# Pairing of the first panel's retained-tile transposes with its sum_t groups on the tensor engine

A Trainium2 kernel in raw Bass, reviewed for correctness before it was run.

## The reference

~~~python
import numpy as np
import jax
import jax.numpy as jnp
def _softmax(x, axis=-1):
    return jax.nn.softmax(x, axis=axis)
def _gelu(x):
    return jax.nn.gelu(x, approximate=True)
def _silu(x):
    return jax.nn.silu(x)
def _sigmoid(x):
    return jax.nn.sigmoid(x)
def _layernorm(x, axis=-1, eps=1e-05):
    m = jnp.mean(x, axis=axis, keepdims=True)
    v = jnp.var(x, axis=axis, keepdims=True)
    return (x - m) / jnp.sqrt(v + eps)
def _scatter_add(tgt, idx, src, axis=0):
    return tgt.at[idx].add(src)
def _segment_sum(src, seg, n):
    return jax.ops.segment_sum(src, seg, n)
kernel_name = 'mk_adj_preln_d1_adj_r2_b00a43'
def setup_inputs(seed: int=0):
    np.random.seed(seed)
    _w = jnp.asarray
    def _rec_inputs():
        import jax
        import jax.numpy as jnp
        _gk = jax.random.key(seed)
        x = 0.0001732 + 1 * jax.random.normal(jax.random.fold_in(_gk, 1), (5120, 64), jnp.float32)
        _a = jax.random.bernoulli(jax.random.fold_in(_gk, 2), 0.00078125, (5120, 5120))
        _af = _a.astype(jnp.float32)
        _af = _af * jax.random.uniform(jax.random.fold_in(_gk, 3), (5120, 5120), jnp.float32, 0.05, 0.02)
        adj = _af
        return (x, adj)
    x, adj = _rec_inputs()
    def _L0_gnn_setup():
        import jax, jax.numpy as jnp
        import numpy as np
        N_USERS = 2048
        N_ITEMS = 3072
        EMB = 64
        LN_EPS = 1e-05
        key = jax.random.key(seed)
        ks = jax.random.split(key, 10)
        N = N_USERS + N_ITEMS
        ego = jax.random.normal(ks[0], (N, EMB), jnp.float32)
        adj = (jax.random.uniform(ks[1], (N, N), jnp.float32) < 0.01).astype(jnp.float32) * 0.02
        xav = float(np.sqrt(6.0 / (EMB + EMB)))
        W_u = jax.random.uniform(ks[2], (EMB, EMB), jnp.float32, -xav, xav)
        W_i = jax.random.uniform(ks[3], (EMB, EMB), jnp.float32, -xav, xav)
        diag_u = jax.random.uniform(ks[4], (N_USERS,), jnp.float32, 0.99, 1.01)
        diag_i = jax.random.uniform(ks[5], (N_ITEMS,), jnp.float32, 0.99, 1.01)
        par_u = jax.random.uniform(ks[6], (2,), jnp.float32, 0.0, 0.99)
        par_i = jax.random.uniform(ks[7], (2,), jnp.float32, 0.0, 0.99)
        ln_gamma = jnp.ones((EMB,), jnp.float32)
        ln_beta = jnp.zeros((EMB,), jnp.float32)
        return {'ego_embeddings': ego, 'adj': adj, 'W_u': W_u, 'diag_u': diag_u, 'par_u': par_u, 'W_i': W_i, 'diag_i': diag_i, 'par_i': par_i, 'ln_gamma': ln_gamma, 'ln_beta': ln_beta}
    _L0_gnn_all = _L0_gnn_setup()
    _L0_gnn_in = {k: v for k, v in _L0_gnn_all.items() if k in ('W_u', 'diag_u', 'par_u', 'W_i', 'diag_i', 'par_i', 'ln_gamma', 'ln_beta')}
    del _L0_gnn_all
    return {'x': x, 'adj': adj, 'L0_gnn_W_u': _L0_gnn_in['W_u'], 'L0_gnn_diag_u': _L0_gnn_in['diag_u'], 'L0_gnn_par_u': _L0_gnn_in['par_u'], 'L0_gnn_W_i': _L0_gnn_in['W_i'], 'L0_gnn_diag_i': _L0_gnn_in['diag_i'], 'L0_gnn_par_i': _L0_gnn_in['par_i'], 'L0_gnn_ln_gamma': _L0_gnn_in['ln_gamma'], 'L0_gnn_ln_beta': _L0_gnn_in['ln_beta']}
def reference(x, adj, L0_gnn_W_u, L0_gnn_diag_u, L0_gnn_par_u, L0_gnn_W_i, L0_gnn_diag_i, L0_gnn_par_i, L0_gnn_ln_gamma, L0_gnn_ln_beta):
    import jax
    import jax.numpy as jnp
    def _L0_gnn_ref(ego_embeddings, adj, W_u, diag_u, par_u, W_i, diag_i, par_i, ln_gamma, ln_beta):
        import jax, jax.numpy as jnp
        import numpy as np
        N_USERS = 2048
        N_ITEMS = 3072
        EMB = 64
        LN_EPS = 1e-05
        nu = diag_u.shape[0]
        res = ego_embeddings
        ego_u = ego_embeddings[:nu]
        ego_i = ego_embeddings[nu:]
        u = par_u[0] * par_u[1] * (diag_u[:, None] * ego_u @ W_u) + ego_u
        i = par_i[0] * par_i[1] * (diag_i[:, None] * ego_i @ W_i) + ego_i
        e = jnp.concatenate([u, i], axis=0)
        h = adj @ (adj.T @ e)
        mu = jnp.mean(h, axis=-1, keepdims=True)
        var = jnp.var(h, axis=-1, keepdims=True)
        out = (h - mu) * jax.lax.rsqrt(var + LN_EPS) * ln_gamma + ln_beta + res
        return out
    h = jnp.maximum(_layernorm(x, axis=-1), 0.0)
    x = x + _L0_gnn_ref(h, adj, L0_gnn_W_u, L0_gnn_diag_u, L0_gnn_par_u, L0_gnn_W_i, L0_gnn_diag_i, L0_gnn_par_i, L0_gnn_ln_gamma, L0_gnn_ln_beta)
    return x
_drawn_inputs = setup_inputs
def setup_inputs(seed=0):
    import zlib
    import numpy as np
    out = dict(_drawn_inputs(seed))
    spreads = {'L0_gnn_ln_gamma': (1.0, 0.2), 'L0_gnn_ln_beta': (0.0, 0.1)}
    factors = {'L0_gnn_diag_u': 8.0, 'L0_gnn_W_i': 2.767, 'L0_gnn_diag_i': 8.0}
    for name, (base, spread) in spreads.items():
        noise = np.random.default_rng([zlib.crc32(name.encode()), seed]).standard_normal(out[name].shape)
        drawn = base * np.exp(spread * noise) if base else spread * noise
        out[name] = jnp.asarray(drawn.astype(out[name].dtype))
    for name, factor in factors.items():
        out[name] = (out[name] * factor).astype(out[name].dtype)
    return out
~~~

## The kernel before

This version passed the check below.

~~~python
import concourse.bass as bass
from concourse import mybir
from contextlib import ExitStack
def gnn_layer_kernel(nc, x, adj, W_u, diag_u, par_u, W_i, diag_i, par_i, gamma, beta, out):
    fp32 = mybir.dt.float32
    ALU = mybir.AluOpType
    ACT = mybir.ActivationFunctionType
    AX = mybir.AxisListType
    P = 128
    Q = 32
    NQ = P // Q
    N, D = x.shape
    BANK = 512
    ROWS = BANK
    GROUPS = N // ROWS
    PAIRS = GROUPS // 2
    RB = ROWS // P
    WIDTH = 2 * BANK
    PANELS = N // WIDTH
    BLOCKS = WIDTH // P
    SEG = WIDTH // NQ
    RETAINED = 5
    RPAIRS = RETAINED // 2
    SPAIRS = PAIRS - RPAIRS
    RING = 6
    HELD_BACK = RETAINED - 1
    HELD_TILES = BLOCKS // 2
    EARLY = 4
    FIRST_LAG = 3
    USER_GROUPS = diag_u.shape[0] // ROWS
    USER_PAIRS = USER_GROUPS // 2
    USER_BLOCKS = USER_GROUPS * RB
    ALL_BLOCKS = GROUPS * RB
    UB = 2 * RB
    EPS = 1e-5
    ctx = ExitStack()
    with ctx:
        def sb(name, shape, dt=fp32):
            return ctx.enter_context(nc.sbuf_tensor(name, shape, dt))
        def pb(name, shape, dt=fp32):
            return ctx.enter_context(nc.psum_tensor(name, shape, dt))
        def sem(name):
            return ctx.enter_context(nc.semaphore(name))
        panel = sb("panel", [P, GROUPS, RB * WIDTH])
        x_sb = sb("x_sb", [P, ALL_BLOCKS, D])
        e_sb = sb("e_sb", [P, ALL_BLOCKS, D])
        at_ring = sb("at_ring", [P, RING, 2, ROWS])
        tT_sb = sb("tT_sb", [D, WIDTH])
        t_blocks = sb("t_blocks", [P, BLOCKS, D])
        t_strided = sb("t_strided", [P, BLOCKS, D])
        ident = sb("ident", [P, P])
        w_blk = sb("w_blk", [P, 2, P])
        c_blk = sb("c_blk", [P, P])
        cg_blk = sb("cg_blk", [P, P])
        diag_sb = sb("diag_sb", [P, ALL_BLOCKS])
        par_sb = sb("par_sb", [P, 2, 2])
        par_product = sb("par_product", [P, 2, 1])
        gamma_sb = sb("gamma_sb", [P, D])
        beta_sb = sb("beta_sb", [P, D])
        eps_sb = sb("eps_sb", [P, 1])
        root_warm = sb("root_warm", [P, 1])
        stats = sb("stats", [P, 2 * PAIRS, 5, UB])
        h_ps = [pb(f"h_ps{k}", [P, BANK]) for k in range(PAIRS)]
        tT_ps = pb("tT_ps", [P, BANK])
        tr_ps = [pb(f"tr_ps{k}", [P, BANK]) for k in range(2)]
        x_in = [sem(f"x_in{u}") for u in range(PAIRS)]
        diag_in = sem("diag_in")
        affine_in = sem("affine_in")
        w_in = sem("w_in")
        w_zeroed = sem("w_zeroed")
        eps_ready = sem("eps_ready")
        ident_ready = sem("ident_ready")
        c_ready = sem("c_ready")
        centred = sem("centred")
        squared = sem("squared")
        summed = sem("summed")
        rooted = sem("rooted")
        normed = sem("normed")
        root_warmed = sem("root_warmed")
        ego_ready = sem("ego_ready")
        ego_turned = sem("ego_turned")
        egoT_ready = sem("egoT_ready")
        y_ready = sem("y_ready")
        res_summed = sem("res_summed")
        res_ready = sem("res_ready")
        e_ready = sem("e_ready")
        h_zeroed = sem("h_zeroed")
        natural_in = [sem(f"natural_in{g}") for g in range(GROUPS)]
        second_in = [sem(f"second_in{g}") for g in range(GROUPS)]
        t_summed = sem("t_summed")
        tr_filled = sem("tr_filled")
        tr_emptied = sem("tr_emptied")
        tT_ready = sem("tT_ready")
        t_turned = sem("t_turned")
        t_ready = sem("t_ready")
        at_filled = sem("at_filled")
        at_used = sem("at_used")
        h_summed = sem("h_summed")
        hT_ready = sem("hT_ready")
        h_turned = sem("h_turned")
        out_ready = sem("out_ready")
        last_out_ready = sem("last_out_ready")
        out_normed = sem("out_normed")
        out_scaled = sem("out_scaled")
        stored = sem("stored")
        vstep = sem("vstep")
        pstep = sem("pstep")
        def slot_natural(g):
            return panel[:, g, :].rearrange("p (r c) -> p r c", r=RB)
        def slot_columns(g, b):
            return slot_natural(g)[:, :, b * P:(b + 1) * P]
        def slots_second(k, b, halves):
            pair = panel[:, 2 * k + halves.start:2 * k + halves.stop, :].rearrange("p g (m c b) -> p (g m) c b", c=Q, b=BLOCKS)
            return pair[:, :, :, b]
        def work(g, k):
            return panel[:, g, k * BANK:(k + 1) * BANK]
        def rows64(ap):
            return ap.rearrange("p (n d) -> p n d", d=D)
        def by_group(bank):
            return bank[:, :].rearrange("p (r h d) -> p h r d", h=2, d=D)
        def per_row(ap):
            return ap.rearrange("p (n o) -> p n o", o=1).to_broadcast([P, UB, D])
        def per_column(ap):
            return ap.rearrange("p (o d) -> p o d", o=1).to_broadcast([P, UB, D])
        def unit(t, u):
            return t[:, u * UB:(u + 1) * UB, :]
        def load_natural(eng, g, p):
            src = adj[g * ROWS:(g + 1) * ROWS, bass.ds(p * WIDTH, WIDTH)]
            eng.dma_start(slot_natural(g), src.rearrange("(p r) c -> p r c", p=P)).then_inc(natural_in[g], 16)
        def load_second(eng, g, p, quadrants):
            for q in quadrants:
                src = adj[g * ROWS:(g + 1) * ROWS, bass.ds(p * WIDTH + q * SEG, SEG)]
                dst = panel[q * Q:(q + 1) * Q, g, :].rearrange("p (m c) -> p m c", c=SEG)
                eng.dma_start(dst, src.rearrange("(m p) c -> p m c", p=Q)).then_inc(second_in[g], 16)
        EGO_SLOT = GROUPS - 1
        OUT_SLOT = 0
        block = ctx.enter_context(nc.Block())
        @block.sync
        def _(sp):
            def load_x(u):
                src = x[u * 2 * ROWS:(u + 1) * 2 * ROWS, :].rearrange("(g p r) d -> p g (r d)", p=P, r=RB)
                dst = unit(x_sb, u).rearrange("p (g r) d -> p g (r d)", r=RB)
                sp.dma_start(dst, src).then_inc(x_in[u], 16)
            load_x(0)
            load_natural(sp, 0, 0)
            sp.wait_ge(w_zeroed, 1)
            for s, W in enumerate((W_u, W_i)):
                for half in range(2):
                    sp.dma_start(w_blk[half * D:(half + 1) * D, s, half * D:(half + 1) * D], W[:, :]).then_inc(w_in, 16)
            for u in range(1, PAIRS):
                load_x(u)
            for g in range(1, GROUPS):
                if g == EGO_SLOT:
                    sp.wait_ge(e_ready, PAIRS)
                load_natural(sp, g, 0)
            def second_half_of_queue(p):
                for g in range(RETAINED, GROUPS):
                    sp.wait_ge(t_summed, p * GROUPS + (g + 1))
                    load_second(sp, g, p, range(0, NQ // 2))
            with sp.Fori(0, PANELS - 1) as p:
                second_half_of_queue(p)
                for g in range(GROUPS):
                    if g < 2 * RPAIRS:
                        sp.wait_ge(h_summed, p * RPAIRS + (g // 2 + 1))
                    elif g < RETAINED:
                        sp.wait_ge(at_used, p * (SPAIRS * BLOCKS) + BLOCKS)
                    else:
                        sp.wait_ge(at_filled, p * (SPAIRS * BLOCKS) + (g // 2 - RPAIRS + 1) * BLOCKS)
                    load_natural(sp, g, p + 1)
            second_half_of_queue(PANELS - 1)
            for k in range(PAIRS):
                if k < PAIRS - 1:
                    sp.wait_ge(out_ready, k + 1)
                for half in range(2):
                    if k == PAIRS - 1:
                        sp.wait_ge(last_out_ready, half + 1)
                    g = 2 * k + half
                    dst = out[g * ROWS:(g + 1) * ROWS, :].rearrange("(p r) d -> p (r d)", p=P)
                    src = x_sb[:, g * RB:(g + 1) * RB, :].rearrange("p r d -> p (r d)")
                    sp.dma_start(dst, src).then_inc(stored, 16)
            sp.wait_ge(stored, 16 * 2 * PAIRS)
        @block.gpsimd
        def _(pool):
            pool.memset(w_blk[:, :, :], 0.0).then_inc(w_zeroed, 1)
            pool.memset(ident[:, :], 0.0).then_inc(pstep, 1)
            pool.wait_ge(pstep, 1)
            pool.affine_select(out=ident[:, :], in_=ident[:, :], compare_op=ALU.not_equal, fill=1.0,
                               base=0, pattern=[[-1, P]], channel_multiplier=1).then_inc(ident_ready, 1)
            for u in range(PAIRS):
                pool.wait_ge(ego_ready, u + 1)
                pool.tensor_tensor(unit(x_sb, u), unit(x_sb, u), unit(e_sb, u), ALU.add).then_inc(res_summed, 1)
            pool.wait_ge(affine_in, 16 * 2)
            for u in range(PAIRS):
                pool.wait_ge(res_summed, u + 1)
                pool.tensor_tensor(unit(x_sb, u), unit(x_sb, u), per_column(beta_sb[:, :]),
                                   ALU.add).then_inc(res_ready, 1)
            pool.memset(c_blk[:, :], 0.0).then_inc(pstep, 1)
            pool.wait_ge(pstep, 2)
            for half in range(2):
                pool.memset(c_blk[half * D:(half + 1) * D, half * D:(half + 1) * D], -1.0 / D).then_inc(pstep, 1)
            pool.wait_ge(pstep, 4)
            pool.wait_ge(ident_ready, 1)
            pool.tensor_tensor(c_blk[:, :], c_blk[:, :], ident[:, :], ALU.add).then_inc(pstep, 1)
            pool.wait_ge(pstep, 5)
            pool.tensor_tensor(cg_blk[:, :].rearrange("p (h d) -> p h d", h=2),
                               c_blk[:, :].rearrange("p (h d) -> p h d", h=2),
                               gamma_sb[:, :].rearrange("p (o d) -> p o d", o=1).to_broadcast([P, 2, D]),
                               ALU.mult).then_inc(c_ready, 1)
            for k in range(PAIRS - 1):
                c = rows64(work(OUT_SLOT, k % 2))
                pool.wait_ge(out_normed, 2 * k + 2)
                pool.tensor_tensor(c, c, per_column(gamma_sb[:, :]), ALU.mult).then_inc(out_scaled, 1)
                pool.wait_ge(out_scaled, k + 1)
                pool.tensor_tensor(unit(x_sb, k), unit(x_sb, k), c, ALU.add).then_inc(out_ready, 1)
        @block.scalar
        def _(act):
            for n, par in enumerate((par_u, par_i)):
                act.dma_start(par_sb[:, n, :], par.rearrange("(o n) -> o n", o=1).to_broadcast([P, 2])).then_inc(diag_in, 16)
            for blocks, diag in ((slice(0, USER_BLOCKS), diag_u), (slice(USER_BLOCKS, ALL_BLOCKS), diag_i)):
                act.dma_start(diag_sb[:, blocks].rearrange("p (g r) -> p g r", r=RB),
                              diag.rearrange("(g p r) -> p g r", p=P, r=RB)).then_inc(diag_in, 16)
            act.wait_ge(eps_ready, 1)
            nc.scalar.activation(root_warm[:, :], eps_sb[:, :], ACT.Sqrt).then_inc(root_warmed, 1)
            def squares(n):
                act.wait_ge(centred, n + 1)
                slot = EGO_SLOT if n < PAIRS else OUT_SLOT
                nc.scalar.activation(work(slot, 2 + n % 2), work(slot, n % 2), ACT.Square).then_inc(squared, 1)
            def root(n):
                act.wait_ge(summed, n + 1)
                nc.scalar.activation(stats[:, n, 3, :], stats[:, n, 2, :], ACT.Sqrt,
                                     bias=eps_sb[:, 0:1], scale=1.0 / D).then_inc(rooted, 1)
            def egoT_copy(u):
                act.wait_ge(ego_turned, u + 1)
                if u >= 2:
                    act.wait_ge(y_ready, u - 1)
                nc.scalar.activation(work(EGO_SLOT, 4 + u % 2), h_ps[u][:, :], ACT.Copy).then_inc(egoT_ready, 1)
            for u in range(PAIRS):
                squares(u)
                if u >= 2:
                    egoT_copy(u - 1)
                root(u)
                act.wait_ge(normed, u + 1)
                nc.scalar.activation(unit(e_sb, u), rows64(work(EGO_SLOT, u % 2)), ACT.Relu).then_inc(ego_ready, 1)
                if u == 0:
                    egoT_copy(0)
            egoT_copy(PAIRS - 1)
            for t, v in ((gamma_sb, gamma), (beta_sb, beta)):
                act.dma_start(t[:, :], v.rearrange("(o n) -> o n", o=1).to_broadcast([P, D])).then_inc(affine_in, 16)
            def slot_back(p, g, blocks=range(BLOCKS)):
                for b in blocks:
                    n = g * BLOCKS + b
                    act.wait_ge(tr_filled, p * (RETAINED * BLOCKS) + (n + 1))
                    src = tr_ps[n % 2][:, :].rearrange("c (r s p) -> c s p r", r=RB, s=RB)
                    dst = slot_columns(g, b).rearrange("c s (p r) -> c s p r", r=RB)
                    nc.scalar.activation(dst, src, ACT.Copy).then_inc(tr_emptied, 1)
            def load_second_half(p, g):
                act.wait_ge(t_summed, p * GROUPS + (g + 1))
                load_second(act, g, p, range(NQ // 2, NQ))
            with act.Fori(0, PANELS) as p:
                for g in range(HELD_BACK):
                    slot_back(p, g)
                slot_back(p, HELD_BACK, range(HELD_TILES))
                for g in range(RETAINED, GROUPS - 1):
                    load_second_half(p, g)
                act.wait_ge(t_summed, p * GROUPS + GROUPS)
                nc.scalar.activation(tT_sb[:, BANK:WIDTH], tT_ps[D:P, :], ACT.Copy).then_inc(tT_ready, 1)
                slot_back(p, HELD_BACK, range(HELD_TILES, BLOCKS))
                load_second_half(p, GROUPS - 1)
            def squares_h(k):
                n = PAIRS + k
                act.wait_ge(h_turned, k + 1)
                for half in range(2):
                    for r in range(RB):
                        j = half * RB + r
                        last = nc.scalar.activation(work(OUT_SLOT, 2)[:, j * D:(j + 1) * D],
                                                    by_group(tr_ps[k % 2])[:, half, r, :], ACT.Square,
                                                    accum_out=stats[:, n, 2, j:j + 1])
                last.then_inc(squared, 1)
                act.wait_ge(squared, n + 1)
                nc.scalar.activation(stats[:, n, 3, :], stats[:, n, 2, :], ACT.Sqrt,
                                     bias=eps_sb[:, 0:1], scale=1.0 / D).then_inc(rooted, 1)
            def hT_copy(k):
                if k < RPAIRS:
                    act.wait_ge(h_summed, (PANELS - 1) * RPAIRS + k + 1)
                else:
                    act.wait_ge(at_used, (PANELS - 1) * (SPAIRS * BLOCKS) + (k - RPAIRS + 1) * BLOCKS)
                if k >= 2:
                    act.wait_ge(h_turned, k - 1)
                nc.scalar.activation(work(OUT_SLOT, 4 + k % 2), h_ps[k][:, :], ACT.Copy).then_inc(hT_ready, 1)
            for k in range(PAIRS + 1):
                if k < PAIRS:
                    hT_copy(k)
                if 1 <= k < PAIRS:
                    squares_h(k - 1)
            n = 2 * PAIRS - 1
            act.wait_ge(h_turned, PAIRS)
            nc.scalar.activation(work(OUT_SLOT, 3).rearrange("p (h r d) -> p h r d", h=2, d=D),
                                 by_group(tr_ps[(PAIRS - 1) % 2]), ACT.Square).then_inc(squared, 1)
            act.wait_ge(summed, PAIRS + 1)
            nc.scalar.activation(stats[:, n, 3, :], stats[:, n, 2, :], ACT.Sqrt,
                                 bias=eps_sb[:, 0:1], scale=1.0 / D).then_inc(rooted, 1)
        @block.vector
        def _(dve):
            chain = [0]
            def link(ins):
                chain[0] += 1
                ins.then_inc(vstep, 1)
                dve.wait_ge(vstep, chain[0])
            nc.vector.memset(eps_sb[:, :], EPS).then_inc(eps_ready, 1)
            def centre(n, src, dst):
                link(nc.vector.reduce_sum(stats[:, n, 0, :], src, axis=AX.X))
                link(nc.vector.tensor_scalar(stats[:, n, 1, :], stats[:, n, 0, :], -1.0 / D, None, ALU.mult))
                nc.vector.tensor_tensor(dst, src, per_row(stats[:, n, 1, :]), ALU.add).then_inc(centred, 1)
            def square_sum(n, slot):
                dve.wait_ge(squared, n + 1)
                nc.vector.reduce_sum(stats[:, n, 2, :], rows64(work(slot, 2 + n % 2)), axis=AX.X).then_inc(summed, 1)
            def norm(n, slot):
                dve.wait_ge(rooted, n + 1)
                link(nc.vector.reciprocal(stats[:, n, 4, :], stats[:, n, 3, :]))
                c = rows64(work(slot, n % 2))
                return nc.vector.tensor_tensor(c, c, per_row(stats[:, n, 4, :]), ALU.mult)
            def e_rows(u):
                dve.wait_ge(y_ready, u + 1)
                y = rows64(h_ps[u][:, :])
                scaled = rows64(work(EGO_SLOT, 6))
                if u:
                    dve.wait_ge(e_ready, u)
                link(nc.vector.tensor_tensor(scaled, y, per_row(diag_sb[:, u * UB:(u + 1) * UB]), ALU.mult))
                dve.wait_ge(res_summed, u + 1)
                nc.vector.tensor_tensor(unit(e_sb, u), unit(e_sb, u), scaled, ALU.add).then_inc(e_ready, 1)
                nc.vector.memset(h_ps[u][:, :], 0.0).then_inc(h_zeroed, 1)
            for u in range(PAIRS + 1):
                if u < PAIRS:
                    dve.wait_ge(x_in[u], 16)
                    if u >= 2:
                        dve.wait_ge(ego_ready, u - 1)
                    centre(u, unit(x_sb, u), rows64(work(EGO_SLOT, u % 2)))
                    square_sum(u, EGO_SLOT)
                    norm(u, EGO_SLOT).then_inc(normed, 1)
                if u == 0:
                    dve.wait_ge(diag_in, 16 * 4)
                    link(nc.vector.tensor_tensor(par_product[:, :, :], par_sb[:, :, 0:1], par_sb[:, :, 1:2], ALU.mult))
                    for n, blocks in enumerate((slice(0, USER_BLOCKS), slice(USER_BLOCKS, ALL_BLOCKS))):
                        link(nc.vector.tensor_scalar(diag_sb[:, blocks], diag_sb[:, blocks], par_product[:, n, :],
                                                     None, ALU.mult))
                    e_rows(0)
                if u >= 2:
                    e_rows(u - 1)
            def take_tT(p):
                dve.wait_ge(t_summed, p * GROUPS + GROUPS)
                nc.vector.tensor_copy(tT_sb[:, 0:BANK], tT_ps[0:D, :]).then_inc(tT_ready, 1)
                take_t(p, 0, t_blocks)
            def take_t(p, n, t):
                dve.wait_ge(t_turned, 2 * p + (n + 1))
                nc.vector.tensor_copy(t[:, :, :], rows64(tT_ps[:, :])).then_inc(t_ready, 1)
            def wait_second(p, g):
                dve.wait_ge(second_in[g], p * (16 * NQ) + 16 * NQ)
            def second_halves(k):
                return slice(max(RETAINED - 2 * k, 0), 2)
            def wait_pair(p, k):
                for half in range(second_halves(k).start, 2):
                    wait_second(p, 2 * k + half)
            def turn_second(p, k, b, halves):
                n = (k - RPAIRS) * BLOCKS + b
                if n >= RING:
                    dve.wait_ge(at_used, p * (SPAIRS * BLOCKS) + (n + 1 - RING))
                turned = nc.vector.transpose(at_ring[:, n % RING, halves, :].rearrange("p g (m c) -> p (g m) c", c=Q),
                                             slots_second(k, b, halves))
                if halves.stop == 2:
                    turned.then_inc(at_filled, 1)
            with dve.Fori(0, PANELS - 1) as p:
                take_tT(p)
                for k in range(RPAIRS, PAIRS):
                    wait_pair(p, k)
                    for b in range(BLOCKS):
                        if (k, b) == (RPAIRS, EARLY):
                            take_t(p, 1, t_strided)
                        turn_second(p, k, b, second_halves(k))
            def scaled_rows(n, bank, half, dst):
                rstd = stats[:, n, 4, half * RB:(half + 1) * RB].rearrange("p (r o) -> p r o", o=1)
                return nc.vector.tensor_tensor(dst.rearrange("p (h r) d -> p h r d", h=2)[:, half, :, :],
                                               by_group(bank)[:, half, :, :], rstd.to_broadcast([P, RB, D]), ALU.mult)
            def norm_h(k):
                n = PAIRS + k
                dve.wait_ge(rooted, n + 1)
                link(nc.vector.reciprocal(stats[:, n, 4, :], stats[:, n, 3, :]))
                if k >= 2:
                    dve.wait_ge(out_ready, k - 1)
                for half in range(2):
                    scaled_rows(n, tr_ps[k % 2], half, rows64(work(OUT_SLOT, k % 2))).then_inc(out_normed, 1)
            last = PANELS - 1
            take_tT(last)
            for k in range(RPAIRS, PAIRS - 1):
                wait_pair(last, k)
                if k == RPAIRS + 1:
                    norm_h(0)
                for b in range(BLOCKS):
                    if (k, b) == (RPAIRS, EARLY):
                        take_t(last, 1, t_strided)
                    turn_second(last, k, b, second_halves(k))
            norm_h(1)
            for half in range(2):
                wait_second(last, 2 * k + 2 + half)
                for b in range(RING // 2):
                    turn_second(last, PAIRS - 1, b, slice(half, half + 1))
            for b in range(RING // 2, BLOCKS):
                turn_second(last, PAIRS - 1, b, slice(0, 2))
            for k in range(2, PAIRS - 1):
                norm_h(k)
            n = 2 * PAIRS - 1
            dve.wait_ge(squared, n + 1)
            nc.vector.reduce_sum(stats[:, n, 2, :], rows64(work(OUT_SLOT, 3)), axis=AX.X).then_inc(summed, 1)
            dve.wait_ge(rooted, n + 1)
            link(nc.vector.reciprocal(stats[:, n, 4, :], stats[:, n, 3, :]))
            dve.wait_ge(h_turned, PAIRS + 1)
            dve.wait_ge(res_ready, PAIRS)
            for half in range(2):
                g = GROUPS - 2 + half
                link(scaled_rows(n, tT_ps, half, rows64(work(OUT_SLOT, 6))))
                nc.vector.tensor_tensor(x_sb[:, g * RB:(g + 1) * RB, :], x_sb[:, g * RB:(g + 1) * RB, :],
                                        rows64(work(OUT_SLOT, 6))[:, half * RB:(half + 1) * RB, :],
                                        ALU.add).then_inc(last_out_ready, 1)
        @block.tensor
        def _(pe):
            def turn_ego(u):
                pe.wait_ge(ego_ready, u + 1)
                for j in range(RB):
                    last = nc.tensor.transpose(h_ps[u][:, j * P:(j + 1) * P],
                                               e_sb[:, u * UB + 2 * j:u * UB + 2 * j + 2, :], ident[:, :])
                last.then_inc(ego_turned, 1)
            def times_W(u):
                pe.wait_ge(egoT_ready, u + 1)
                for j in range(RB):
                    last = nc.tensor.matmul(h_ps[u][:, j * P:(j + 1) * P],
                                            work(EGO_SLOT, 4 + u % 2)[:, j * P:(j + 1) * P],
                                            w_blk[:, 0 if u < USER_PAIRS else 1, :], start=True, stop=True)
                last.then_inc(y_ready, 1)
            def turn_tiles(p, g, blocks):
                for b in blocks:
                    n = g * BLOCKS + b
                    if n >= 2:
                        pe.wait_ge(tr_emptied, p * (RETAINED * BLOCKS) + (n - 1))
                    for rb in range(RB):
                        last = nc.tensor.transpose(tr_ps[n % 2][:, rb * P:(rb + 1) * P],
                                                   slot_columns(g, b)[:, rb, :], ident[:, :])
                    last.then_inc(tr_filled, 1)
            def tiles_beside(g):
                if 1 <= g <= HELD_BACK:
                    return g - 1, range(BLOCKS)
                if g == RETAINED:
                    return HELD_BACK, range(HELD_TILES)
                return None, ()
            def sum_t(p, g, turned, blocks):
                pe.wait_ge(natural_in[g], p * 16 + 16)
                for rb in range(RB):
                    for half in range(2):
                        last = nc.tensor.matmul(tT_ps[half * D:(half + 1) * D, :], e_sb[:, g * RB + rb, :],
                                                slot_natural(g)[:, rb, half * BANK:(half + 1) * BANK],
                                                start=(g == 0 and rb == 0),
                                                stop=(g == GROUPS - 1 and rb == RB - 1))
                    if rb == RB - 1:
                        last.then_inc(t_summed, 1)
                    turn_tiles(p, turned, blocks[len(blocks) * rb // RB:len(blocks) * (rb + 1) // RB])
            def turn_t(columns):
                for b in range(BLOCKS):
                    last = nc.tensor.transpose(tT_ps[:, b * D:(b + 1) * D], columns(b), ident[0:D, 0:D])
                last.then_inc(t_turned, 1)
            def finish_t(p):
                turn_tiles(p, HELD_BACK, range(HELD_TILES, HELD_TILES + 1))
                pe.wait_ge(tT_ready, 2 * p + 2)
                turn_tiles(p, HELD_BACK, range(HELD_TILES + 1, HELD_TILES + 2))
                turn_t(lambda b: tT_sb[:, b * P:(b + 1) * P])
                turn_tiles(p, HELD_BACK, range(HELD_TILES + 2, BLOCKS))
            def rows_of_h(k):
                pe.wait_ge(hT_ready, k + 1)
                if k >= 2:
                    pe.wait_ge(out_normed, 2 * (k - 1))
                if k == 0:
                    pe.wait_ge(c_ready, 1)
                rows = work(OUT_SLOT, 4 + k % 2).rearrange("d (p r) -> d r p", r=RB)
                for matrix, bank in ((c_blk, tr_ps[k % 2]), (cg_blk, tT_ps))[:1 if k < PAIRS - 1 else 2]:
                    for rb in range(RB):
                        last = nc.tensor.matmul(bank[:, rb * P:(rb + 1) * P], rows[:, rb, :], matrix[:, :],
                                                start=True, stop=True)
                    last.then_inc(h_turned, 1)
            def sum_h(p, k, between=None):
                if k == 0:
                    pe.wait_ge(t_ready, 2 * p + 1)
                if k == RPAIRS:
                    pe.wait_ge(t_ready, 2 * p + 2)
                if 2 * k < RETAINED:
                    pe.wait_ge(tr_emptied, p * (RETAINED * BLOCKS) + min(2 * k + 2, RETAINED) * BLOCKS)
                for b in range(BLOCKS):
                    if b == BLOCKS // 2 and between is not None:
                        rows_of_h(between)
                    n = (k - RPAIRS) * BLOCKS + b
                    if k >= RPAIRS:
                        pe.wait_ge(at_filled, p * (SPAIRS * BLOCKS) + (n + 1))
                    for half in range(2):
                        if 2 * k + half < RETAINED:
                            t, tile = t_blocks, slot_columns(2 * k + half, b)
                        else:
                            t, tile = t_strided, at_ring[:, n % RING, half, :]
                        last = nc.tensor.matmul(h_ps[k][half * D:(half + 1) * D, :], t[:, b, :], tile,
                                                start=False, stop=True, skip_group_check=True)
                    if k >= RPAIRS:
                        last.then_inc(at_used, 1)
                if k < RPAIRS:
                    last.then_inc(h_summed, 1)
                if k == 0:
                    turn_t(lambda b: tT_sb[:, :].rearrange("d (c b) -> d c b", b=BLOCKS)[:, :, b])
            pe.wait_ge(ident_ready, 1)
            turn_ego(0)
            pe.wait_ge(w_in, 16 * 4)
            times_W(0)
            for g in range(GROUPS):
                if 1 <= g < PAIRS:
                    turn_ego(g)
                if 2 <= g <= PAIRS:
                    times_W(g - 1)
                if g % 2 == 0:
                    pe.wait_ge(e_ready, g // 2 + 1)
                sum_t(0, g, *tiles_beside(g - FIRST_LAG))
            finish_t(0)
            pe.wait_ge(h_zeroed, PAIRS)
            with pe.Fori(0, PANELS - 1) as p:
                for k in range(PAIRS):
                    sum_h(p, k)
                for g in range(GROUPS):
                    sum_t(p + 1, g, *tiles_beside(g))
                finish_t(p + 1)
            for k in range(PAIRS):
                sum_h(PANELS - 1, k, k - 1 if k else None)
            rows_of_h(PAIRS - 1)
_INS = ['x', 'adj', 'L0_gnn_W_u', 'L0_gnn_diag_u', 'L0_gnn_par_u', 'L0_gnn_W_i', 'L0_gnn_diag_i',
        'L0_gnn_par_i', 'L0_gnn_ln_gamma', 'L0_gnn_ln_beta']
_OUTS = [((5120, 64), 'float32')]
def kernel(**inputs):
    import numpy as _np
    import concourse.bacc as _bacc
    from concourse import mybir as _mybir
    from concourse.bass_utils import run_bass_kernel_spmd as _run
    nc = _bacc.Bacc("TRN2", target_bir_lowering=False, num_devices=1,
                    dynamic_dma_scratch_size=1024)
    arrays, args = {}, []
    for name in _INS:
        a = _np.ascontiguousarray(inputs[name])
        arrays[f"in_{name}_dram"] = a
        args.append(nc.dram_tensor(f"in_{name}_dram", a.shape, _mybir.dt.from_np(a.dtype), kind="ExternalInput").ap())
    for i, (shape, dtype) in enumerate(_OUTS):
        dt = _mybir.dt.from_np(_np.dtype(dtype))
        args.append(nc.dram_tensor(f"out_{i}_dram", shape, dt, kind="ExternalOutput").ap())
    gnn_layer_kernel(nc, *args)
    r = _run(nc, [arrays], core_ids=[0])
    return r.results[0]["out_0_dram"]
~~~

## The change

In the first panel, the tensor engine interleaves the 128x128 transposes of the retained adjacency slots with the matmuls that accumulate t. The constant `FIRST_LAG` sets how many groups behind the steady-state pairing these transposes run, because the ego prologue shares the same engines. Reducing the lag from 3 to 2 starts the transposes one group earlier. That should give ScalarE an earlier start on copying the slots back and shorten the first panel's tail.

~~~diff
--- before.py
+++ after.py
@@ -25,9 +25,9 @@
     RING = 6
     HELD_BACK = RETAINED - 1
     HELD_TILES = BLOCKS // 2
     EARLY = 4
-    FIRST_LAG = 3
+    FIRST_LAG = 2
     USER_GROUPS = diag_u.shape[0] // ROWS
     USER_PAIRS = USER_GROUPS // 2
     USER_BLOCKS = USER_GROUPS * RB
     ALL_BLOCKS = GROUPS * RB
~~~

## The check

The check is the build for the chip, then a run in the instruction-level simulator with its race detector on. The run must end, and the outputs must be finite and agree with the reference within bounds. The ways it can end:

A. it passes
B. a data race: two accesses to the same memory (SBUF, PSUM or DRAM) that nothing orders, a PSUM bank conflict among them
C. a semaphore race: a wait that different increments can meet, or an increment or clear that is not ordered with a wait and can change what the wait sees
D. deadlock or hang: instructions wait on each other for ever, whether the build finds the cycle, the simulator stops, or the run times out
E. NaN or inf turns up in an output or on the way
F. wrong values: finite, but they differ from the reference by more than the check allows
G. a read of memory that was never written or still holds another tile's data, or an access out of bounds
H. the build refuses the kernel: no space, an operand or instruction that the hardware rules do not allow, or a check of the builder such as low-precision accumulation
I. the chip stops the program with an error

## The review, before the run

**Constants.** GROUPS=10, PAIRS=5, RB=4, BLOCKS=8, RETAINED=5, HELD_BACK=4, HELD_TILES=4, PANELS=5. The only use of the constant is `sum_t(0, g, *tiles_beside(g - FIRST_LAG))`. With lag 3, slots 0..3 were turned beside g=4..7 and half of slot 4 beside g=8. With lag 2 they are turned beside g=3..6 and g=7.

**Tile counts: safe.** All 36 tiles before `finish_t(0)` are still issued in the order n=0..35. `finish_t` adds the last four, giving 40 = RETAINED*BLOCKS. `tr_filled` and `tr_emptied` keep their totals, so the bases `p * (RETAINED * BLOCKS)` in later panels still hold.

**Slot data: safe.** Slot s is turned beside group s+3. The `natural_in[s]` wait was taken earlier on the same engine by `sum_t(0, s)`. ScalarE writes a slot block back only after `tr_filled`, which follows the matmuls that read that slot.

**PSUM banks: safe.** `tr_ps[0..1]` are not used by the ego prologue, which works in `h_ps[u]`. Reuse of a `tr_ps` bank is guarded by `pe.wait_ge(tr_emptied, ... + (n - 1))`.

**EGO_SLOT: safe.** Slot 9 is loaded only after `sp.wait_ge(e_ready, PAIRS)`, which is unchanged.

**PE against ScalarE over tr_ps: the place that deserves the least trust.** Only `slot_back` increments `tr_emptied`. ScalarE reaches `slot_back` only inside its `Fori`, after the whole ego prologue, whose last wait on PE is in `egoT_copy(PAIRS - 1)`. That call is `egoT_copy(4)` and begins with `act.wait_ge(ego_turned, u + 1)`, that is `ego_turned >= 5`. The fifth increment comes from `turn_ego(4)`, which PE issues in the g loop under `if 1 <= g < PAIRS`, at g=4.

PE at g=3 with the new lag runs as follows:
- `turn_ego(3)` brings `ego_turned` to 4, and `times_W(2)` brings `y_ready` to 3.
- `sum_t(0, 3, 0, range(8))` follows, since `tiles_beside(1)` returns slot 0 with all eight tiles.
- After rb=0 it issues tiles n=0 and n=1. These need no wait and bring `tr_filled` to 2.
- After rb=1 it comes to n=2 and executes `pe.wait_ge(tr_emptied, 1)`.

ScalarE over the same stretch:
- At u=4 it runs `squares(4)`, then `egoT_copy(3)`, which needs `ego_turned >= 4` and `y_ready >= 2`; both are met.
- It then runs `root(4)` and the Relu, so `ego_ready` is 5.
- `egoT_copy(4)` waits for `ego_turned >= 5` while the value is 4. `slot_back(0, 0)` lies behind it in program order.

PE therefore waits for a `tr_emptied` increment that ScalarE cannot issue, and ScalarE waits for `turn_ego(4)`, which lies behind PE's wait. Both streams are in order, and no other engine increments either semaphore.

The rest then stops too. VectorE halts in `e_rows(3)` at `y_ready >= 4`, because `times_W(3)` is also at g=4. SP halts at `e_ready >= 5`. GpSimd halts at `affine_in >= 32`, whose DMAs ScalarE issues after `egoT_copy(4)`.

With lag 3 the first turned tile sat beside g=4. `turn_ego(4)` and `times_W(3)` had already been issued, so ScalarE could leave its prologue. Three was the smallest workable lag; it was a dependency limit and not a tuning choice.

**Other failures first?** Up to the stop, the only instructions moved earlier are the transposes of tiles 0 and 1, which read loaded data into idle banks. No new race, uninitialised read or build rule is involved. Numerics are untouched because no arithmetic changes.

Chances: A 2%, B 1%, C 1%, D 94%, E 0%, F 1%, G 0.5%, H 0.5%, I 0%.

Forecast: D

## The result

The version deadlocked.

~~~text
DeadlockException: Deadlock detected!
simulate(): machine quiescent with 40 timeline(s) still parked — deadlock:
  core 0 I-1060: parked on DeviceAcquire { device: Engine { engine: PE, component: WAIT_STAGE }, role: OTHER, parts: DeviceParts { mask: 65535, mode: 0 } }
  core 0 I-1060: parked on SemWait { wait: SyncWait { sync_type: semaphore, id: 148, ant_name: Some("tr_emptied"), wait_mode: sem_ge_imm, wait_value: Some(1), wait_reg: None }, receive_overhead_ns: 29 }
  core 0 I-1061: parked on DeviceAcquire { device: Engine { engine: PE, component: WAIT_STAGE }, role: OTHER, parts: DeviceParts { mask: 65535, mode: 0 } }
  core 0 I-1062: parked on DeviceAcquire { device: Engine { engine: PE, component: WAIT_STAGE }, role: OTHER, parts: DeviceParts { mask: 65535, mode: 0 } }
  core 0 I-1063: parked on DeviceAcquire { device: Engine { engine: PE, component: WAIT_STAGE }, role: OTHER, parts: DeviceParts { mask: 65535, mode: 0 } }
  core 0 I-1065: parked on DeviceAcquire { device: Engine { engine: PE, component: WAIT_STAGE }, role: OTHER, parts: DeviceParts { mask: 65535, mode: 0 } }
  core 0 I-1066: parked on DeviceAcquire { device: Engine { engine: PE, component: WAIT_STAGE }, role: OTHER, parts: DeviceParts { mask: 65535, mode: 0 } }
  core 0 I-1067: parked on DeviceAcquire { device: Engine { engine: PE, component: WAIT_STAGE }, role: OTHER, parts: DeviceParts { mask: 65535, mode: 0 } }
  core 0 I-1068: parked on DeviceAcquire { device: Engine { engine: PE, component: WAIT_STAGE }, role: OTHER, parts: DeviceParts { mask: 65535, mode: 0 } }
  core 0 I-1078: parked on DeviceAcquire { device: Engine { engine: PE, component: ISSUE_QUEUE }, role: OTHER, parts: DeviceParts { mask: 65535, mode: 0 } }
  core 0 I-276: parked on SemWa
~~~

## Why

The fault is the value `FIRST_LAG = 2`. It reaches the program only through `sum_t(0, g, *tiles_beside(g - FIRST_LAG))` in the first panel's group loop on the tensor engine.

**Where PE stops.** At g=3 the call is `tiles_beside(1)`, which returns slot 0 and all eight blocks. `sum_t` spreads them over RB=4 row blocks, two tiles after each. After rb=0 come tiles n=0 and n=1, for which `if n >= 2` asks for no wait. After rb=1 comes n=2, and `pe.wait_ge(tr_emptied, p * (RETAINED * BLOCKS) + (n - 1))` with p=0 asks for 1.

The message shows this wait: `ant_name: Some("tr_emptied")`, `wait_value: Some(1)`. On PE only n=2 of panel 0 gives the value 1. The other PE waits on this semaphore ask for more: n=3 asks for 2, the waits in `sum_h` start at 16, and later panels add 40 each. The instructions listed from I-1061 to I-1068 are parked on PE's `WAIT_STAGE`, and I-1078 on its `ISSUE_QUEUE`, which fits a stream held up at that wait.

**Code order on the two engines.**
- PE: `turn_ego(3)` at g=3, then the wait for `tr_emptied >= 1` inside `sum_t(0, 3, ...)`, then `turn_ego(4)` at g=4.
- ScalarE: `egoT_copy(PAIRS - 1)`, which begins with `act.wait_ge(ego_turned, u + 1)`, that is 5; then the gamma and beta loads; then the `Fori` whose `slot_back` holds the only increments of `tr_emptied`.

When PE reaches n=2, it has issued `turn_ego(0)` to `turn_ego(3)`, so `ego_turned` can reach only 4. The fifth increment lies behind PE's wait. ScalarE's first `tr_emptied` increment lies behind its wait for that fifth increment. Each engine waits for something that stands later in the other's stream. No other engine increments either semaphore.

By the code the rest stops in consequence. VectorE waits in `e_rows(3)` for `y_ready >= 4`, because `times_W(3)` is also at g=4. SP waits for `e_ready >= 5` before loading slot 9. GpSimd waits for `affine_in >= 32`, whose loads stand after `egoT_copy(4)` on ScalarE.

**Repair.** No separate repair is shown. The smallest one is `FIRST_LAG = 3`, which is the version before the change, and that version passed the check. The first turned tile then stands beside g=4. `turn_ego(4)` and `times_W(3)` are issued at the top of that trip, so `ego_turned` reaches 5 before PE asks for a `tr_emptied` increment. This removes the cycle and does not merely silence the check.

Another repair would keep lag 2 and issue `turn_ego(4)` at g=3, after `times_W(2)` and before `sum_t`. By the code ScalarE sets `ego_ready` to 5 before `egoT_copy(4)`, so PE's wait there could be met. This is not run.

**What is not settled.** The printed message is cut off at I-276, so the wait of ScalarE, and those of VectorE, SP and GpSimd, come from the code and not from the message. Lags 0 and 1 are not run; by the same count PE would reach n=2 earlier still, at g=1 and g=2, and would stop at the same wait, though by the code ScalarE would then be held earlier, in `squares`, by way of VectorE's wait for `y_ready`.

## On a chip

A chip would hang as well, until the runtime's timeout, since nothing can raise either semaphore any further. This rests on the code's order and on the Trainium skill's "Debugging Trainium Hangs" page, which names unsatisfiable semaphore waits as a cause of kernel hangs; no chip run is shown.

## The review in hindsight

The review was right in both letter and mechanism. The deciding step was to ask who increments `tr_emptied` and what stands before that increment in ScalarE's program: "Only `slot_back` increments `tr_emptied`", reached only after `egoT_copy(4)` with its wait for `ego_turned >= 5`. It then counted PE's stream tile by tile at g=3 and found `pe.wait_ge(tr_emptied, 1)` at n=2, with `ego_turned` at 4. The message shows the wait for `tr_emptied` and its value 1.

The review did not stop at the totals, which still balance: 36 tiles plus four make 40 under either lag. Nor did it stop at the bank guard on `tr_ps`, which is sound for data but is the very wait that never ends. The positions it gives for the other engines follow from the code, but the cut-off message neither confirms nor contradicts them. No real flaw was found.

## What to carry to other kernels

When a change moves work earlier in one engine's stream, list every wait that moves with it and find the increment that meets each one. Then read backwards from that increment on its own engine to the waits before it, and check that none of them needs, directly or through a third engine, something that stands behind the moved wait. Totals that still balance show nothing about this order. A lag or offset constant between interleaved phases may encode a dependency, so count the semaphore values at the first trip where the phases meet.
